# A change to a kernel

A Trainium2 kernel in raw Bass. Each change is traced through the code before it is run; then its result is given, and at the end why.

## The kernel

This version passes the check below. Parts that the changes do not touch are left out, as marked.

~~~python
import concourse.bass as bass
from concourse import mybir
from contextlib import ExitStack
class Chain:
    def __init__(self, engine, sem, base=0):
        self.engine, self.sem, self.base, self.n = engine, sem, base, 0
    def link(self, instruction):
        self.n += 1
        instruction.then_inc(self.sem, 1)
        self.engine.wait_ge(self.sem, self.base + self.n)
def reuse(engine, sem, n):
    if not (isinstance(n, int) and n == 0):
        engine.wait_ge(sem, n)
def at(k, each, offset):
    return k * each + offset
# ... lines 16 to 25 left out
def gnn_kernel(nc, x, src, dst, edge, W1, b1, g1, be1, W2, b2, g2, be2, W3, b3, eps1, out):
# ... lines 27 to 32 left out
    ds = bass.ds
    P = 128
    NODES, D = x.shape
    EDGES = edge.shape[0]
    EPS = 1e-5
    TG = 5
    EG = TG * P
    S = 5
    G = EDGES // EG
    SB = G // S
    WIN = 48
    NW = -(-NODES // WIN)
    HC = TG * D
    NP = 125
    NT = NODES // NP
    CT = 4
    CN = CT * NP
    PT = S * CT
    PIECES = NT // PT
    CHUNKS = NT // CT
    TABLE_POOL = 3 * NODES // 4
    BODY = 4 * S
    BODIES = G // BODY
# ... lines 56 to 61 left out
    x_v = x.rearrange("(p t) c -> p t c", p=NP)
# ... lines 63 to 65 left out
    counts_dram = nc.dram_tensor("counts_scratch", (NODES,), fp32, kind="Internal").ap()
    shares_dram = nc.dram_tensor("shares_scratch", (NODES,), fp32, kind="Internal").ap()
# ... lines 68 to 70 left out
    ctx = ExitStack()
    with ctx:
        def sb(where, name, shape, dt=fp32):
            return where.enter_context(nc.sbuf_tensor(name, shape, dt))
        in_use = []
        def sem(name):
            in_use.append(nc.alloc_semaphore(name))
            return in_use[-1]
        def sems(name):
            return [sem(f"{name}{s}") for s in range(S)]
# ... lines 81 to 84 left out
        steps = ctx.enter_context(nc.semaphore("steps"))
        def carry_wait(engine):
            engine.sem_inc(steps, 1)
        gathered_x = [ctx.enter_context(nc.semaphore(f"gathered_x{s}")) for s in range(2 * S)]
        gathered_x1 = [ctx.enter_context(nc.semaphore(f"gathered_x1{s}")) for s in range(2 * S)]
        gathered_general = ctx.enter_context(nc.semaphore("gathered_general"))
        table = sb(ctx, "table", [P, NODES + WIN])
        x_nodes = sb(ctx, "x_nodes", [NP, NT * D])
        src_idx = sb(ctx, "src_idx", [P, (SB + 1) * S * TG], int32)
        rel5 = sb(ctx, "rel5", [P, G, TG])
        base_all = sb(ctx, "base_all", [P, G])
        base_row = sb(ctx, "base_row", [1, SB, 8], int32)
        idx_ring = sb(ctx, "idx_ring", [P, S, TG], int32)
        ident = sb(ctx, "ident", [P, P])
        halves = sb(ctx, "halves", [P, P])
        window = sb(ctx, "window", [P, WIN])
        flag = sb(ctx, "flag", [1, 1], int32)
# ... lines 102 to 118 left out
        PS = ctx.enter_context(nc.psum_tensor("PS", [P, 8, 512], fp32))
        def banks(first, n, parts, cols):
            return PS[0:parts, first:first + n, :].rearrange("p b c -> p (b c)")[:, 0:cols]
        WORD = 4
        TABLE_AT = 16512
        table_bytes = table[0:D, 0:NODES].bitcast(mybir.dt.uint8)
        x3 = x_nodes[:, :].rearrange("p (t c) -> p t c", c=D)
        table_t = table[:, 0:NODES].rearrange("f (p t) -> f t p", t=NT)
        idx_flat = idx_ring[:, :, :].rearrange("p s j -> p (s j)")
        EVERY = S
        PERIODS = BODY // EVERY
        COPIED_SLOT = EVERY + 4
        BY_DVE, BY_ACT = 4, 3
        STEP = 32
# ... lines 133 to 140 stand in the diff
            return [dve.snap(reg, min_val=0, max_val=NODES - 1) for reg in pair_regs[two]]
# ... lines 142 to 164 left out
        s_x = sem("s_x")
# ... lines 166 to 169 left out
        with ExitStack() as here:
# ... lines 171 to 191 left out
                    def _(sp):
                        sp.dma_start(src_rows[:, :], src_v).then_inc(s_src, 16)
                        sp.dma_start(dst_rows[:, :], dst_v).then_inc(s_dst, 16)
                        sp.dma_start(base_in[:, :], first_v, allow_slow_non_contiguous=True).then_inc(s_first, 16)
                        sp.dma_start(x_nodes[:, :], x_v.rearrange("p t c -> p (t c)")).then_inc(s_x, 16)
                        sp.wait_ge(at_made, 2)
                        sp.dma_start(copied_at_dram, at_rows[:, :, :]).then_inc(copied_at_stored, 16)
# ... lines 199 to 225 left out
                    def _(pe):
                        pe.wait_ge(s_ident, 1)
                        for q in range(S):
                            pe.wait_ge(src_float, q + 1)
                            if q >= 2:
                                pe.wait_ge(pieces_taken, q - 1)
                            turn_indices(pe, q, q, index_tiles(src_rows), pieces_put)
# ... lines 233 to 254 left out
            Z = sb(here, "Z", [P, RING, TG, 2 * D])
# ... lines 256 to 260 left out
            off = sb(here, "off", [P, 1])
# ... lines 262 to 267 stand in the diff
            dst_taken = sem("dst_taken")
# ... lines 269 to 275 left out
            count_added = sem("count_added")
# ... lines 277 to 279 left out
            zt_taken = sem("zt_taken")
            dense_done = sem("dense_done")
# ... lines 282 to 291 left out
            with nc.Block() as block:
                @block.sync
                def _(sp):
                    def body(k, slots):
                        for s in range(slots):
                            if isinstance(k, int) and k == 0 and s == RING:
                                sp.wait_ge(copied_at_stored, 16)
                                for row in range(2):
                                    sp.dma_start(copied_at[row * PERIODS:(row + 1) * PERIODS, :, :],
                                                 copied_at_dram[1:, row, :].rearrange("(k t) p -> t k p", t=PERIODS)
                                                 ).then_inc(copied_at_loaded, 16)
# ... lines 303 to 309 stand in the diff
                        r = g % RING
                        if g >= RING:
# ... lines 312 to 322 stand in the diff
                    for q in range(S):
# ... lines 324 to 339 left out
                    def turn_rows(k, s):
# ... lines 341 to 351 stand in the diff
                        pe.wait_ge(zt_taken, at(k, BODY, s + 1))
                        if ab == 0:
# ... lines 354 to 357 left out
                        if alone:
                            nc.tensor.matmul(PS[D:P, bank, 0:HC], W1_sb[:, :], ZT[:, s % 2, HC:2 * HC],
# ... lines 360 to 377 stand in the diff
                    pe.wait_ge(var_in, 1)
# ... lines 379 to 381 left out
                def _(act):
# ... lines 383 to 386 left out
                    def body(k, slots):
                        for s in range(slots):
                            act.wait_ge(rows_done, at(k, BODY, s + 1))
                            wait_at(act, dense_done, k, BODY, s - 1)
# ... lines 391 to 396 stand in the diff
                    act.dma_start(h_dram[G - 1], h_ring[0:D, 2, :]).then_inc(h_stored[2], 16)
# ... lines 398 to 402 left out
                def _(dve):
# ... lines 404 to 435 left out
                    def one_hot(k, s):
                        wait_at(dve, dense_done, k, BODY, s + 1 - 10)
                        nc.vector.tensor_tensor(
                            hot[:, s // 2 % 5, s % 2, :, :], window[:, :].unsqueeze(1).to_broadcast([P, TG, WIN]),
                            rel5[:, ds(at(k, BODY, s), 1), :].rearrange("p g t -> p (g t)").unsqueeze(2)
# ... lines 441 to 448 stand in the diff
                        for c in range(2):
                            nc.vector.bn_stats(stats[:, ds(at(k, 120, 12 * q + 6 * c), 6)],
                                               PS[:, bank + c, 0:HC]).then_inc(stats_done, 1)
# ... lines 452 to 457 left out
                    def body(k, slots):
                        firsts = {}
                        for q in range(slots // 2):
                            for t in range(-(-2 * q // S), (2 * q + 1) // S + 1):
                                firsts[t] = load_pair_windows(dve, at(k, 4, t), t % 2)
                            one_hot(k, 2 * q + 2)
# ... lines 464 to 469 stand in the diff
                            dve.wait_ge(dense_done, G)
                            nc.vector.bn_stats(stats[:, 6 * (G - 1):6 * G], PS[:, bank, 0:HC]).then_inc(stats_done, 1)
                            count(k, 2 * q, firsts[0])
                            dve.wait_ge(h_stored[q % 5], 32 * k)
                            nc.vector.tensor_scalar(h_ring[0:D, q % 5, :].rearrange("p (c e) -> p c e", c=2),
                                                    PS[0:D, bank:bank + 2, 0:HC], b1c[0:D, :], None,
                                                    ALU.add).then_inc(h_ready, 1)
# ... lines 477 to 482 stand in the diff
                    dve.wait_ge(mean_put, 1)
# ... lines 484 to 496 left out
        def pass_b(here):
            hT = sb(here, "hT", [P, 5, EG])
            mT = sb(here, "mT", [P, 5, EG])
            msg = sb(here, "msg", [P, 5, TG, 2, D])
            hot = sb(here, "hot", [P, 5, 2, TG, WIN])
# ... lines 502 to 504 left out
            rows_dve = sem("rows_dve")
            rows_act = sem("rows_act")
# ... lines 507 to 518 stand in the diff
                        for q in range(slots // 2):
# ... lines 520 to 581 left out
                def _(dve):
# ... lines 583 to 601 left out
                    def body(k, slots):
# ... lines 603 to 610 left out
                        for q in range(slots // 2):
                            pair = (2 * (q - BEHIND), 2 * (q - BEHIND) + 1)
                            one_hot(k, q + 1, 1 if slots < BODY and q + 1 == slots // 2 else 2)
                            load_behind(pair)
# ... lines 615 to 642 stand in the diff
            silu_done = sem("gb_silu_done")
            turned = sem("gb_turned")
            msg_ready = sem("gb_msg_ready")
            hot_ready = sem("gb_hot_ready")
# ... lines 647 to 653 stand in the diff
                def _(sp):
                    with sp.If(sp.value_load(flag[0:1, 0:1], min_val=0, max_val=1) > 0):
                        with sp.Fori(0, G) as g:
                            sp.wait_ge(silu_done, g + 1)
                            sp.dma_start(h_slot[:, :], h_dram[g]).then_inc(h_in, 16)
                @block.scalar
                def _(act):
                    with act.If(act.value_load(flag[0:1, 0:1], min_val=0, max_val=1) > 0):
                        act.sem_inc(silu_done, 1)
                        with act.Fori(0, G) as g:
                            act.wait_ge(h_in, g * 16 + 16)
                            act.wait_ge(turned, g + 1)
                            act.activation(silu_slot[:, :], h_slot[:, :], ACT.Silu, bias=shift_col[0:D, :],
                                           scale=scale_col[0:D, :]).then_inc(silu_done, 1)
# ... lines 668 to 674 stand in the diff
                            pe.wait_ge(silu_done, g + 2)
# ... lines 676 to 682 left out
                            carry_wait(pe)
                            with pe.Fori(0, NW) as w:
# ... lines 685 to 704 stand in the diff
                            outside(dve, chain, cur, rel5[:, ds(g, 1), :].rearrange("p a t -> p (a t)"),
                                    base_all[:, ds(g, 1)], P)
                            carry_wait(dve)
                            with dve.Fori(0, NW) as w:
# ... lines 709 to 714 left out
                                dve.wait_ge(hot_ready, g * NW + w + 1)
                                nc.vector.tensor_scalar(cur[:, 0, :], cur[:, 0, :], -float(WIN), None,
# ... lines 717 to 724 stand in the diff
        def halves_of(put, i):
# ... lines 726 to 744 left out
        def shares_of(var, i):
            return var[:, i * PT:(i + 1) * PT].unsqueeze(2).to_broadcast(wide_z)
# ... lines 747 to 754 stand in the diff
            root = sb(here, "root_n", [D, 1])
            act_ring = sb(here, "act_ring", [D, S, CN])
# ... lines 757 to 773 stand in the diff
# ... lines 774 to 788 left out
# ... lines 789 to 809 stand in the diff
                        else:
                            sp.wait_ge(x1_by_dve, i + 1 - POOL_PIECES)
                        sp.dma_start(x1_v[:, i * PT * D:(i + 1) * PT * D],
                                     x_nodes[:, i * PT * D:(i + 1) * PT * D]).then_inc(x1_stored, 16)
# ... lines 814 to 825 stand in the diff
# ... lines 826 to 832 left out
                    for i in range(POOL_PIECES):
# ... lines 834 to 836 left out
                        nc.gpsimd.tensor_tensor(piece(i), piece(i), shares_of(var_z, i),
# ... lines 838 to 860 stand in the diff
                                pe.wait_ge(h2_ready, (i - 1) * S + s + 1)
                            nc.tensor.matmul(PS[0:D, s, 0:CN].rearrange("f (t p) -> f t p", t=CT),
                                             W2_sb[:, :], table_t[:, ds((i * S + s) * CT, CT), :],
                                             start=True, stop=True).then_inc(h2_put, 1)
# ... lines 865 to 868 left out
                    for i in range(PIECES):
                        if i >= 2:
                            pe.wait_ge(n_z_ready, i - 1)
                        for s in range(S):
                            pe.wait_ge(act_ready[s], i + 1)
                            for t in range(CT):
                                last = nc.tensor.transpose(halves_of(PS, i)[:, s * CT + t, :],
                                                           act_ring[:, s, t * NP:(t + 1) * NP], ident[0:D, 0:D])
# ... lines 877 to 892 stand in the diff
                            carry_wait(act)
                            act.activation(table_t[0:D, ds((i * S + s) * CT, CT), :],
                                           PS[0:D, s, 0:CN].rearrange("f (t p) -> f t p", t=CT),
                                           ACT.Identity, bias=b2c[:, :]).then_inc(h2_ready, 1)
# ... lines 897 to 919 left out
                    deviation(PIECES - 2, PIECES - 1)
# ... lines 921 to 931 stand in the diff
                        nc.vector.tensor_tensor(sums, sums, shares[D:P, n, :], ALU.mult).then_inc(means_done, 1)
                    def turn(i):
                        for s in range(S):
                            k = i * S + s
                            dve.wait_ge(h2_ready, k + 1)
                            nc.vector.bn_stats(stats[:, ds(k * 6, 6)], table_t[0:D, ds(k * CT, CT), :]
                                               ).then_inc(h2_stats, 1)
# ... lines 939 to 970 left out
        with ExitStack() as here:
# ... lines 972 to 975 left out
            SUMS = 4
# ... lines 977 to 980 left out
            dve_copied = sem("dve_copied")
            act_copied = sem("act_copied")
# ... lines 983 to 992 left out
            def by_engine(k, s):
# ... lines 994 to 1011 stand in the diff
                return table_t[0:D, c * CT:(c + 1) * CT, :].rearrange("f (u a) p -> f u a p", a=2)[:, :, odd, :]
            with nc.Block() as block:
                @block.sync
                def _(sp):
                    def load(k, s):
                        wait_at(sp, sum_put, k, BODY, s + 1 - RING)
                        sp.dma_start(E[:, s % RING, :, :], edge_v[at(k, BODY, s)]).then_inc(e_loaded[s % RING], 16)
                    def body(k, slots):
                        for s in range(slots):
                            load(k, s)
                    all_bodies(sp, body)
# ... lines 1023 to 1089 left out
                def _(act):
                    def body(k, slots):
                        for s in range(slots):
                            act.wait_ge(sum_put, at(k, BODY, s + 1))
                            wait_at(act, summed, k, BODY, s + 1 - RING)
# ... lines 1095 to 1103 stand in the diff
                    act.wait_ge(x1T_odd, CHUNKS)
                    act.wait_ge(x1T_even, CHUNKS)
# ... lines 1106 to 1108 left out
                def _(dve):
# ... lines 1110 to 1120 left out
                    def body(k, slots):
                        for s in range(slots):
                            if s % S == 0:
                                load_windows(dve, at(k, 4, s // S))
                                firsts = windows_of_turn(dve)
                            if not (slots < BODY and s + AHEAD >= slots):
# ... lines 1127 to 1135 stand in the diff
                    nc.vector.tensor_scalar(W3T[0:D, :], W3T[0:D, :], eps1c[0:D, :], None, ALU.mult)
# ... lines 1137 to 1160 left out
                def _(sp):
                    with sp.If(sp.value_load(flag[0:1, 0:1], min_val=0, max_val=1) > 0):
                        with sp.Fori(0, G) as g:
                            sp.wait_ge(msg_ready, g + 1)
                            sp.dma_start(E[:, :, :], edge_v[g]).then_inc(e_in, 16)
# ... lines 1166 to 1177 left out
                def _(act):
                    with act.If(act.value_load(flag[0:1, 0:1], min_val=0, max_val=1) > 0):
                        act.sem_inc(msg_ready, 1)
                        with act.Fori(0, G) as g:
                            act.wait_ge(sum_in, g + 1)
                            act.wait_ge(added, g * NW + 1)
                            act.activation(msg[:, :, :], E[:, :, :], ACT.Relu).then_inc(msg_ready, 1)
# ... lines 1185 to 1246 left out
                def _(sp):
                    for i in range(PIECES):
                        sp.wait_ge(y_ready, i + 1)
                        sp.dma_start(out_v[:, i * PT * D:(i + 1) * PT * D],
                                     x_nodes[:, i * PT * D:(i + 1) * PT * D]).then_inc(y_stored, 16)
                    sp.wait_ge(y_stored, 16 * PIECES)
                @block.tensor
                def _(pe):
                    for i in range(PIECES):
                        if i >= 2:
                            pe.wait_ge(biased, i - 1)
                        for t in range(PT):
                            last = nc.tensor.matmul(halves_of(PS, i)[:, t, :], table_t[:, i * PT + t, :], W3T[:, :],
                                                    start=True, stop=True)
                        last.then_inc(lin_put, 1)
# ... lines 1262 to 1321 left out
~~~

## The check

Each version is built for the chip and then run in the instruction-level simulator with its race detector on. The run must end, and the outputs must be finite and agree with the reference within bounds. A version can fail by a data race, a semaphore race, a deadlock, NaN or inf, wrong values, a read of memory that it has not written, or a refusal by the build. The simulator fills memory that was never written with NaN and refuses most reads of bytes that still belong to an earlier tile.

## Change 1, to the kernel above

~~~diff
--- before.py
+++ after.py
@@ -133,8 +133,33 @@
         copied_at = sb(ctx, "copied_at", [2 * PERIODS, BODIES, P], int32)
         copied_at_stored = ctx.enter_context(nc.semaphore("copied_at_stored"))
         copied_at_loaded = ctx.enter_context(nc.semaphore("copied_at_loaded"))
+        counts_out = ctx.enter_context(nc.semaphore("counts_out"))
+        shares_out = ctx.enter_context(nc.semaphore("shares_out"))
         copied_at_dram = nc.dram_tensor("copied_at_scratch", (SB, 2, P), int32, kind="Internal").ap()
         COPIED = [g for g in range(COPIED_SLOT, G, EVERY)]
+        def copy_rows(engine, kind, row, k, T, step, copy, to, copied):
+            row = PERIODS * row + T
+            _, columns = nc.values_load_multi_w_load_instructions(
+                copied_at[row:row + 1, ds(at(k, 1, 0), 1), step * STEP:(step + 1) * STEP].rearrange("o a n -> o (a n)"),
+                [kind], min_val=TABLE_AT, max_val=TABLE_AT + WORD * (NODES - 1),
+                skip_runtime_bounds_check_because="src holds numbers of nodes")
+            for n, column in enumerate(columns):
+                last = copy(to[:, T % 2, step * STEP + n:step * STEP + n + 1].bitcast(mybir.dt.uint8),
+                            table_bytes[:, ds(column - TABLE_AT, WORD)])
+            if step == P // STEP - 1:
+                last.then_inc(copied, 1)
+        def by_act(to, of):
+            return nc.scalar.activation(to, of, ACT.Copy)
+        def by_dve(to, of):
+            return nc.vector.tensor_copy(to, of)
+        def outside(dve, chain, cur, rel, base, parts):
+            one = cur[:, 1, :]
+            chain.link(nc.vector.tensor_scalar(cur[:, 0, :], rel, 0.0, None, ALU.is_lt))
+            chain.link(nc.vector.tensor_scalar(one, rel, float(WIN - 1), None, ALU.is_gt))
+            chain.link(nc.vector.tensor_tensor(cur[:, 0, :], cur[:, 0, :], one, ALU.add))
+            chain.link(nc.vector.tensor_scalar(one, rel, base, 1.0, ALU.add, ALU.add))
+            chain.link(nc.vector.tensor_tensor(cur[:, 0, :], cur[:, 0, :], one, ALU.mult))
+            chain.link(nc.vector.tensor_scalar(cur[:, 0, :], cur[:, 0, :], -1.0, None, ALU.add))
         window_regs = [nc.vector.alloc_register(f"window_reg{s}") for s in range(S)]
         pair_regs = [[nc.vector.alloc_register(f"window_reg_{two}_{s}") for s in range(S)] for two in range(2)]
         def pair_windows(dve, two):
@@ -262,6 +287,37 @@
             var = sb(here, "var", [P, 1])
             ones_bf = sb(here, "ones_bf", [P, D], bf16)
             hot = sb(here, "hot_a", [P, 5, 2, TG, WIN], bf16)
+            rows_dve = sb(here, "a_rows_by_dve", [D, 2, P])
+            rows_act = sb(here, "a_rows_by_act", [D, 2, P])
+            hot_out = sb(here, "hot_outside", [P, TG, WIN], bf16)
+            cur_out = sb(here, "cur_outside", [P, 2, TG])
+            A_COPIED_SLOT = BODY + 4
+            TURN_FROM = 2
+            dve_copied = sem("a_dve_copied")
+            act_copied = sem("a_act_copied")
+            x_put = sem("a_x_put")
+            x_ready = sem("a_x_ready")
+            sums_zeroed = sem("sums_zeroed")
+            counts_done = sem("counts_done")
+            ga_hot_ready = sem("ga_hot_ready")
+            ga_summed = sem("ga_summed")
+            ga_added = sem("ga_added")
+            ga_moved_on = sem("ga_moved_on")
+            ga_chain = sem("ga_chain")
+            def by_engine(k, s):
+                return s % EVERY == COPIED_SLOT % EVERY and not (isinstance(k, int) and k * BODY + s < A_COPIED_SLOT)
+            def copied_count(k, s):
+                return at(k, PERIODS, (s - COPIED_SLOT % EVERY) // EVERY - (PERIODS - 1))
+            def chunks_of(k, s):
+                if not (isinstance(k, int) and k == 0):
+                    return ()
+                return [c for c in (2 * (s - TURN_FROM), 2 * (s - TURN_FROM) + 1) if 0 <= c < CHUNKS]
+            def xT_put(c, odd):
+                return PS[odd * D:(odd + 1) * D, 1 + 2 * (c % 2), P:P + 2 * NP].rearrange("f (u p) -> f u p", p=NP)
+            def xT_rows(c, odd):
+                return table_t[0:D, c * CT:(c + 1) * CT, :].rearrange("f (u a) p -> f u a p", a=2)[:, :, odd, :]
+            def copies_in_turn(k, s):
+                return EVERY * (PERIODS - 1) <= s if isinstance(k, int) and k == 0 else k is not BODIES
             dst_float = sem("dst_float")
             first_float = sem("first_float")
             dst_put = sem("dst_put")
@@ -303,7 +359,9 @@
                             wait_at(sp, rows_done, k, BODY, s + 1 - RING)
                             sp.dma_start(Z[:, s % RING, :, D:2 * D], edge_v[at(k, BODY, s)]).then_inc(e_loaded[s % RING], 16)
                     all_bodies(sp, body)
-                    sp.wait_ge(s_x, 16)
+                    sp.wait_ge(counts_done, 1)
+                    sp.dma_start(counts_dram.rearrange("(o n) -> o n", o=1), table[D:D + 1, 0:NODES]).then_inc(counts_out, 16)
+                    sp.wait_ge(sums_zeroed, 1)
                 @block.gpsimd
                 def _(pool):
                     for g in range(G):
@@ -312,11 +370,15 @@
                             pool.wait_ge(rows_done, g + 1 - RING)
                             carry_wait(pool)
                         for j in range(TG):
+                            if g >= A_COPIED_SLOT and g in COPIED and j in (BY_DVE, BY_ACT):
+                                continue
                             n = g * TG + j
                             nc.gpsimd.indirect_dma_start(
                                 out=Z[:, r, j, 0:D], out_offset=None, in_=x,
                                 in_offset=bass.IndirectOffsetOnAxis(ap=src_idx[:, n:n + 1], axis=0)
                             ).then_inc(gathered[r], 16)
+                    pool.wait_ge(counts_out, 16)
+                    nc.gpsimd.memset(table[D:P, :], 0.0).then_inc(sums_zeroed, 1)
                 @block.tensor
                 def _(pe):
                     pe.wait_ge(dst_float, 1)
@@ -341,11 +403,38 @@
                         r = s % RING
                         wait_at(pe, zt_taken, k, BODY, s - 1)
                         pe.wait_ge(e_loaded[r], at(k, 32, 16 * (s // RING) + 16))
-                        pe.wait_ge(gathered[r], at(k, 32 * TG, 16 * TG * (s // RING) + 16 * TG))
+                        put = banks(2 * (s % 2), 2, P, EG)
+                        own = (BY_DVE, BY_ACT) if by_engine(k, s) else ()
+                        for j, copied, rows in ((BY_DVE, dve_copied, rows_dve), (BY_ACT, act_copied, rows_act)):
+                            if j in own:
+                                pe.wait_ge(copied, copied_count(k, s))
+                                nc.tensor.matmul(put[0:D, j * P:(j + 1) * P], ident[0:D, 0:D],
+                                                 rows[:, s // EVERY % 2 ^ 1, :], start=True, stop=True)
+                                nc.tensor.matmul(put[D:P, j * P:(j + 1) * P], Z[:, r, j, D:2 * D], ident[:, :],
+                                                 start=True, stop=True)
+                        pe.wait_ge(gathered[r], gathered_by(k, s))
                         for j in range(TG):
-                            last = nc.tensor.transpose(banks(2 * (s % 2), 2, P, EG)[:, j * P:(j + 1) * P],
-                                                       Z[:, r, j, :], ident[:, :])
+                            if j not in own:
+                                last = nc.tensor.transpose(put[:, j * P:(j + 1) * P], Z[:, r, j, :], ident[:, :])
                         last.then_inc(rows_done, 1)
+                    def gathered_by(k, s):
+                        if s % EVERY != COPIED_SLOT % EVERY:
+                            return at(k, 32 * TG, 16 * TG * (s // RING) + 16 * TG)
+                        if isinstance(k, int):
+                            g = k * BODY + s
+                            return sum(48 if c >= A_COPIED_SLOT else 16 * TG for c in range(g % RING, g + 1, RING))
+                        return at(k, 2 * 48, 48 * (s // RING + 1) + 2 * (16 * TG - 48))
+                    def turn_x(k, s):
+                        for c in chunks_of(k, s):
+                            if c >= 2:
+                                pe.wait_ge(x_ready, 2 * (c - 1))
+                            else:
+                                pe.wait_ge(s_x, 16)
+                            for u in range(2):
+                                last = nc.tensor.transpose(PS[:, 1 + 2 * (c % 2), P + u * NP:P + (u + 1) * NP],
+                                                           x_nodes[:, (4 * c + 2 * u) * D:(4 * c + 2 * u + 2) * D],
+                                                           ident[0:NP, 0:NP])
+                            last.then_inc(x_put, 1)
                     def dense(k, s, alone):
                         q, ab = s // 2, s % 2
                         bank = 4 + 2 * (q % 2)
@@ -360,18 +449,31 @@
                                              start=True, stop=True)
                         pe.wait_ge(hot_ready, at(k, BODY, s + 1))
                         for j in range(TG):
-                            last = nc.tensor.matmul(PS[0:D, bank + ab, HC:HC + WIN], ones_bf[:, :],
+                            last = nc.tensor.matmul(PS[D:P, bank + ab, HC:HC + WIN], ones_bf[:, :],
                                                     hot[:, q % 5, ab, j, :], start=(j == 0), stop=(j == TG - 1))
                         last.then_inc(dense_done, 1)
                     def body(k, slots):
                         for s in range(slots):
                             if not (slots < BODY and s == slots - 1):
                                 turn_rows(k, s + 1)
+                            turn_x(k, s)
                             dense(k, s, slots < BODY and s == slots - 1)
                     turn_rows(0, 0)
                     all_bodies(pe, body)
                     pe.wait_ge(count_added, G)
                     pe.wait_ge(h_ready, PAIRS + 1)
+                    with pe.If(pe.value_load(flag[0:1, 0:1], min_val=0, max_val=1) > 0):
+                        pe.sem_inc(ga_summed, 1)
+                        with pe.Fori(0, G) as g:
+                            pe.wait_ge(ga_moved_on, g * NW + 1)
+                            carry_wait(pe)
+                            with pe.Fori(0, NW) as w:
+                                pe.wait_ge(ga_hot_ready, g * NW + w + 1)
+                                pe.wait_ge(ga_added, g * NW + w + 1)
+                                for j in range(TG):
+                                    last = nc.tensor.matmul(PS[D:P, 1, 0:WIN], ones_bf[:, :], hot_out[:, j, :],
+                                                            start=(j == 0), stop=(j == TG - 1))
+                                last.then_inc(ga_summed, 1)
                     pe.wait_ge(mean_in, 1)
                     nc.tensor.matmul(PS[:, 6, 0:1], halves[:, :], moments[:, 0:1], start=True,
                                      stop=True).then_inc(mean_put, 1)
@@ -391,6 +493,16 @@
                             act.activation(ZT[:, s % 2, :], banks(2 * (s % 2), 2, P, EG), ACT.Copy).then_inc(zt_taken, 1)
                             if s % 2 == 1 and not (isinstance(k, int) and k == 0 and s == 1):
                                 store(k, s // 2 - 1)
+                            for c in chunks_of(k, s):
+                                act.wait_ge(x_put, c + 1)
+                                for odd in range(2):
+                                    act.activation(xT_rows(c, odd), xT_put(c, odd), ACT.Copy).then_inc(x_ready, 1)
+                            if slots == BODY and s % EVERY < P // STEP and copies_in_turn(k, s):
+                                if isinstance(k, int) and s == EVERY * (PERIODS - 1):
+                                    act.wait_ge(x_ready, 2 * CHUNKS)
+                                    act.wait_ge(copied_at_loaded, 32)
+                                copy_rows(act, mybir.EngineType.Activation, 1, k, s // EVERY, s % EVERY, by_act, rows_act,
+                                          act_copied)
                     all_bodies(act, body)
                     store(BODIES, 1)
                     act.wait_ge(h_ready, PAIRS + 1)
@@ -441,8 +553,19 @@
                             .to_broadcast([P, TG, WIN]), ALU.is_equal).then_inc(hot_ready, 1)
                     def count(k, s, firsts):
                         wait_at(dve, count_added, k, BODY, s)
-                        nc.vector.tensor_tensor(table[0:D, ds(firsts[s % S], WIN)], table[0:D, ds(firsts[s % S], WIN)],
-                                                PS[0:D, 4 + s % 4, HC:HC + WIN], ALU.add).then_inc(count_added, 1)
+                        nc.vector.tensor_tensor(table[D:P, ds(firsts[s % S], WIN)], table[D:P, ds(firsts[s % S], WIN)],
+                                                PS[D:P, 4 + s % 4, HC:HC + WIN], ALU.add).then_inc(count_added, 1)
+                    def copy_steps(k, q):
+                        steps = P // STEP * PERIODS
+                        for n in range(q * steps * 2 // BODY, (q + 1) * steps * 2 // BODY):
+                            T, step = n // (P // STEP), n % (P // STEP)
+                            if isinstance(k, int):
+                                if T < PERIODS - 1:
+                                    continue
+                                if step == 0:
+                                    dve.wait_ge(x_ready, 2 * CHUNKS)
+                                    dve.wait_ge(copied_at_loaded, 32)
+                            copy_rows(dve, mybir.EngineType.DVE, 0, k, T, step, by_dve, rows_dve, dve_copied)
                     def pair(k, q, firsts):
                         bank = 4 + 2 * (q % 2)
                         dve.wait_ge(dense_done, at(k, BODY, 2 * q + 2))
@@ -464,6 +587,8 @@
                             pair(k, q, firsts)
                             if 2 * q + 3 < slots or slots == BODY:
                                 one_hot(k, 2 * q + 3)
+                            if slots == BODY:
+                                copy_steps(k, q)
                         if slots < BODY:
                             q = slots // 2
                             bank = 4 + 2 * (q % 2)
@@ -477,6 +602,32 @@
                     one_hot(0, 0)
                     one_hot(0, 1)
                     all_bodies(dve, body)
+                    dve.wait_ge(count_added, G)
+                    with dve.If(dve.value_load(flag[0:1, 0:1], min_val=0, max_val=1) > 0):
+                        dve.sem_inc(ga_added, 1)
+                        dve.sem_inc(ga_moved_on, 1)
+                        with dve.Fori(0, G) as g:
+                            chain = Chain(dve, ga_chain, g * 6)
+                            dve.wait_ge(ga_moved_on, g * NW + 1)
+                            outside(dve, chain, cur_out, rel5[:, ds(g, 1), :].rearrange("p a t -> p (a t)"),
+                                    base_all[:, ds(g, 1)], P)
+                            carry_wait(dve)
+                            with dve.Fori(0, NW) as w:
+                                dve.wait_ge(ga_summed, g * NW + w + 1)
+                                dve.wait_ge(ga_moved_on, g * NW + w + 1)
+                                nc.vector.tensor_tensor(
+                                    hot_out[:, :, :], window[:, :].unsqueeze(1).to_broadcast([P, TG, WIN]),
+                                    cur_out[:, 0, :].unsqueeze(2).to_broadcast([P, TG, WIN]),
+                                    ALU.is_equal).then_inc(ga_hot_ready, 1)
+                                dve.wait_ge(ga_hot_ready, g * NW + w + 1)
+                                nc.vector.tensor_scalar(cur_out[:, 0, :], cur_out[:, 0, :], -float(WIN), None,
+                                                        ALU.add).then_inc(ga_moved_on, 1)
+                                dve.wait_ge(ga_summed, g * NW + w + 2)
+                                dve.wait_ge(ga_added, g * NW + w + 1)
+                                nc.vector.tensor_tensor(table[D:P, ds(w * WIN, WIN)], table[D:P, ds(w * WIN, WIN)],
+                                                        PS[D:P, 1, 0:WIN], ALU.add).then_inc(ga_added, 1)
+                        dve.wait_ge(ga_added, G * NW + 1)
+                    dve.sem_inc(counts_done, 1)
                     chain = Chain(dve, a_chain)
                     dve.wait_ge(stats_done, G)
                     nc.vector.bn_aggr(moments[:, :], stats[:, :]).then_inc(mean_in, 1)
@@ -507,12 +658,22 @@
             hot_ready = sem("hot_ready")
             summed = sem("summed")
             added = sem("added")
+            counts = sb(here, "counts", [NP, NT])
+            counts_in = sem("counts_in")
+            shares_made = sem("shares_made")
+            count_chain = sem("count_chain")
             DVE_TILES = 2
             BEHIND = 2
             def turned_rows(q, by_act):
                 bank, tiles = 2 * (q % 2) + by_act, TG - DVE_TILES if by_act else DVE_TILES
                 return PS[:, bank, 0:tiles * P].rearrange("p (j a c) -> p j a c", j=tiles, a=2)
             with nc.Block() as block:
+                @block.gpsimd
+                def _(pool):
+                    pool.dma_start(counts[:, :], counts_dram.rearrange("(p t) -> p t", p=NP)).then_inc(counts_in, 16)
+                    pool.wait_ge(shares_made, 1)
+                    pool.dma_start(shares_dram.rearrange("(p t) -> p t", p=NP), counts[:, :]).then_inc(shares_out, 16)
+                    pool.wait_ge(shares_out, 16)
                 @block.sync
                 def _(sp):
                     def body(k, slots):
@@ -615,28 +776,27 @@
                             add_behind(pair[0])
                             take(k, q, 2)
                             add_behind(pair[1])
+                            if isinstance(k, int) and k == 0 and q == 5:
+                                make_shares()
                         if slots < BODY:
                             last = range(2 * (slots // 2 - BEHIND), slots)
                             take(k, slots // 2, 1)
                             load_behind(last)
                             for s in last:
                                 add_behind(s)
+                    def make_shares():
+                        chain = Chain(dve, count_chain)
+                        dve.wait_ge(counts_in, 16)
+                        chain.link(nc.vector.tensor_scalar(counts[:, :], counts[:, :], 1.0, None, ALU.max))
+                        nc.vector.reciprocal(counts[:, :], counts[:, :]).then_inc(shares_made, 1)
                     one_hot(0, 0, 2)
                     all_bodies(dve, body)
         with ExitStack() as here:
             pass_b(here)
-        def outside(dve, chain, cur, rel, base, parts):
-            one = cur[:, 1, :]
-            chain.link(nc.vector.tensor_scalar(cur[:, 0, :], rel, 0.0, None, ALU.is_lt))
-            chain.link(nc.vector.tensor_scalar(one, rel, float(WIN - 1), None, ALU.is_gt))
-            chain.link(nc.vector.tensor_tensor(cur[:, 0, :], cur[:, 0, :], one, ALU.add))
-            chain.link(nc.vector.tensor_scalar(one, rel, base, 1.0, ALU.add, ALU.add))
-            chain.link(nc.vector.tensor_tensor(cur[:, 0, :], cur[:, 0, :], one, ALU.mult))
-            chain.link(nc.vector.tensor_scalar(cur[:, 0, :], cur[:, 0, :], -1.0, None, ALU.add))
         with ExitStack() as here:
             h_slot = sb(here, "h_slot", [D, EG])
             silu_slot = sb(here, "silu_slot", [D, EG])
-            msg = sb(here, "msg_g", [P, TG, 2 * D])
+            msg = sb(here, "msg_g", [P, TG, D])
             hot = sb(here, "hot_g", [P, TG, WIN])
             cur = sb(here, "cur_g", [P, 2, TG])
             h_in = sem("gb_h_in")
@@ -647,7 +807,6 @@
             summed = sem("gb_summed")
             added = sem("gb_added")
             moved_on = sem("gb_moved_on")
-            ones_set = sem("gb_ones_set")
             gb_chain = sem("gb_chain")
             with nc.Block() as block:
                 @block.sync
@@ -668,7 +827,6 @@
                 @block.tensor
                 def _(pe):
                     with pe.If(pe.value_load(flag[0:1, 0:1], min_val=0, max_val=1) > 0):
-                        pe.wait_ge(ones_set, 1)
                         pe.sem_inc(turned, 1)
                         pe.sem_inc(summed, 1)
                         with pe.Fori(0, G) as g:
@@ -685,20 +843,19 @@
                                 pe.wait_ge(hot_ready, g * NW + w + 1)
                                 pe.wait_ge(added, g * NW + w + 1)
                                 for j in range(TG):
-                                    last = nc.tensor.matmul(PS[:, 1, 0:WIN], msg[:, j, :], hot[:, j, :],
+                                    last = nc.tensor.matmul(PS[D:P, 1, 0:WIN], msg[:, j, :], hot[:, j, :],
                                                             start=(j == 0), stop=(j == TG - 1))
                                 last.then_inc(summed, 1)
                 @block.vector
                 def _(dve):
                     with dve.If(dve.value_load(flag[0:1, 0:1], min_val=0, max_val=1) > 0):
-                        nc.vector.memset(msg[:, :, 0:D], 1.0).then_inc(ones_set, 1)
                         dve.sem_inc(added, 1)
                         dve.sem_inc(moved_on, 1)
                         dve.sem_inc(msg_ready, 1)
                         with dve.Fori(0, G) as g:
                             chain = Chain(dve, gb_chain, g * 6)
                             dve.wait_ge(turned, g + 2)
-                            nc.vector.tensor_copy(msg[:, :, D:2 * D],
+                            nc.vector.tensor_copy(msg[:, :, :],
                                                   PS[:, 2, 0:HC].rearrange("p (t c) -> p t c", c=D)
                                                   ).then_inc(msg_ready, 1)
                             dve.wait_ge(moved_on, g * NW + 1)
@@ -717,8 +874,8 @@
                                                         ALU.add).then_inc(moved_on, 1)
                                 dve.wait_ge(summed, g * NW + w + 2)
                                 dve.wait_ge(added, g * NW + w + 1)
-                                nc.vector.tensor_tensor(table[:, ds(w * WIN, WIN)], table[:, ds(w * WIN, WIN)],
-                                                        PS[:, 1, 0:WIN], ALU.add).then_inc(added, 1)
+                                nc.vector.tensor_tensor(table[D:P, ds(w * WIN, WIN)], table[D:P, ds(w * WIN, WIN)],
+                                                        PS[D:P, 1, 0:WIN], ALU.add).then_inc(added, 1)
         wide_z = [NP, PT, D]
         def piece(i):
             return x3[:, i * PT:(i + 1) * PT, :]
@@ -747,8 +904,6 @@
         clear_semaphores()
         with ExitStack() as here:
             QUARTER = NODES // 4
-            x_ring = sb(here, "x_ring", [NP, S, CT, D])
-            counts = sb(here, "counts", [NP, NT])
             shares = sb(here, "shares", [P, 4, QUARTER])
             stats = sb(here, "stats_n", [D, CHUNKS * 6])
             moments = sb(here, "moments_n", [D, 2])
@@ -757,17 +912,9 @@
             square = sb(here, "square_n", [NP, 2, PT, D])
             mean_z = sb(here, "mean_z_n", [NP, PT])
             var_z = sb(here, "var_z_n", [NP, NT])
-            x_loaded = sems("x_loaded")
-            x_turned = sems("x_turned")
-            counts_out = sem("counts_out")
-            counts_in = sem("counts_in")
-            shares_made = sem("shares_made")
-            shares_out = sem("shares_out")
             shares_in = [sem(f"shares_in{n}") for n in range(4)]
             means_done = sem("means_done")
             last_mean_done = sem("last_mean_done")
-            count_chain = sem("count_chain")
-            xT_ready = sems("xT_ready")
             h2_put = sem("h2_put")
             h2_ready = sem("h2_ready")
             h2_stats = sem("h2_stats")
@@ -789,21 +936,9 @@
             x1_by_dve = sem("x1_by_dve")
             x1_stored = sem("x1_stored")
             POOL_PIECES = 2
-            def x_rows(i, s, odd):
-                return table_t[0:D, ds((i * S + s) * CT, CT), :].rearrange("f (u a) p -> f u a p", a=2)[:, :, odd, :]
-            def x_put(s, odd):
-                return PS[odd * D:(odd + 1) * D, s, 0:2 * NP].rearrange("f (u p) -> f u p", p=NP)
             with nc.Block() as block:
                 @block.sync
                 def _(sp):
-                    def turn(i):
-                        for s in range(S):
-                            reuse(sp, x_turned[s], i)
-                            sp.dma_start(x_ring[:, s, :, :], x_v[:, ds((i * S + s) * CT, CT), :]
-                                         ).then_inc(x_loaded[s], 16)
-                    turn(0)
-                    with sp.Fori(1, PIECES) as i:
-                        turn(i)
                     for i in range(PIECES):
                         if i < POOL_PIECES:
                             sp.wait_ge(x1_by_pool, i + 1)
@@ -814,12 +949,6 @@
                     sp.wait_ge(x1_stored, 16 * PIECES)
                 @block.gpsimd
                 def _(pool):
-                    pool.dma_start(counts_dram.rearrange("(o n) -> o n", o=1), table[0:1, 0:NODES]).then_inc(counts_out, 16)
-                    pool.wait_ge(counts_out, 16)
-                    pool.dma_start(counts[:, :], counts_dram.rearrange("(p t) -> p t", p=NP)).then_inc(counts_in, 16)
-                    pool.wait_ge(shares_made, 1)
-                    pool.dma_start(shares_dram.rearrange("(p t) -> p t", p=NP), counts[:, :]).then_inc(shares_out, 16)
-                    pool.wait_ge(shares_out, 16)
                     for n in (3, 0, 1, 2):
                         pool.dma_start(shares[D:P, n, :],
                                        shares_dram[n * QUARTER:(n + 1) * QUARTER].partition_broadcast(D)
@@ -838,23 +967,8 @@
                                                 ALU.mult).then_inc(x1_by_pool, 1)
                 @block.tensor
                 def _(pe):
-                    def turn(i):
-                        for s in range(S):
-                            pe.wait_ge(x_loaded[s], i * 16 + 16)
-                            reuse(pe, xT_ready[s], i * 2)
-                            carry_wait(pe)
-                            for u in range(2):
-                                last = nc.tensor.transpose(PS[:, s, u * NP:(u + 1) * NP],
-                                                           x_ring[:, s, 2 * u:2 * u + 2, :].rearrange("p t c -> p (t c)"),
-                                                           ident[0:NP, 0:NP])
-                            last.then_inc(x_turned[s], 1)
-                    turn(0)
-                    with pe.Fori(1, PIECES) as i:
-                        turn(i)
                     pe.wait_ge(means_done, 3)
                     pe.wait_ge(last_mean_done, 1)
-                    for s in range(S):
-                        pe.wait_ge(xT_ready[s], 2 * PIECES)
                     def turn(i):
                         for s in range(S):
                             if not isinstance(i, int):
@@ -877,16 +991,6 @@
                             last.then_inc(act_turned[s], 1)
                 @block.scalar
                 def _(act):
-                    act.wait_ge(counts_out, 16)
-                    def turn(i):
-                        for s in range(S):
-                            act.wait_ge(x_turned[s], i + 1)
-                            carry_wait(act)
-                            for odd in range(2):
-                                act.activation(x_rows(i, s, odd), x_put(s, odd), ACT.Copy).then_inc(xT_ready[s], 1)
-                    turn(0)
-                    with act.Fori(1, PIECES) as i:
-                        turn(i)
                     def turn(i):
                         for s in range(S):
                             act.wait_ge(h2_put, i * S + s + 1)
@@ -921,11 +1025,7 @@
                     deviation(PIECES - 1, PIECES)
                 @block.vector
                 def _(dve):
-                    chain = Chain(dve, count_chain)
                     nc.vector.tensor_scalar(eps1c[:, :], eps_c[:, :], 1.0, None, ALU.add)
-                    dve.wait_ge(counts_in, 16)
-                    chain.link(nc.vector.tensor_scalar(counts[:, :], counts[:, :], 1.0, None, ALU.max))
-                    nc.vector.reciprocal(counts[:, :], counts[:, :]).then_inc(shares_made, 1)
                     for n in range(3):
                         sums = table[D:P, n * QUARTER:(n + 1) * QUARTER]
                         dve.wait_ge(shares_in[n], 16)
@@ -994,18 +1094,6 @@
                 return s % EVERY == COPIED_SLOT % EVERY and not (isinstance(k, int) and k * BODY + s < COPIED_SLOT)
             def copied_count(k, s):
                 return at(k, PERIODS, (s - COPIED_SLOT % EVERY) // EVERY)
-            def copy_rows(engine, kind, row, k, s, copy, to, copied):
-                T = s // EVERY
-                step = s % EVERY
-                row = PERIODS * row + T
-                _, nodes = nc.values_load_multi_w_load_instructions(
-                    copied_at[row:row + 1, ds(at(k, 1, 0), 1), step * STEP:(step + 1) * STEP].rearrange("o a n -> o (a n)"),
-                    [kind], min_val=TABLE_AT, max_val=TABLE_AT + WORD * (NODES - 1), skip_runtime_bounds_check_because="src holds numbers of nodes")
-                for n, node in enumerate(nodes):
-                    last = copy(to[:, T % 2, step * STEP + n:step * STEP + n + 1].bitcast(mybir.dt.uint8),
-                                table_bytes[:, ds(node - TABLE_AT, WORD)])
-                if step == P // STEP - 1:
-                    last.then_inc(copied, 1)
             def x1_put(c, odd):
                 return PS[odd * D:(odd + 1) * D, c % S, 0:2 * NP].rearrange("f (u p) -> f u p", p=NP)
             def x1_rows(c, odd):
@@ -1095,9 +1183,8 @@
                             act.activation(msg[:, s % RING, :, :].rearrange("p t c -> p (t c)"), PS[:, s % SUMS, 0:HC],
                                            ACT.Relu).then_inc(msg_ready, 1)
                             if slots == BODY and s % EVERY < P // STEP:
-                                copy_rows(act, mybir.EngineType.Activation, 1, k, s, by_act, rows_act, act_copied)
-                    def by_act(to, of):
-                        return act.activation(to, of, ACT.Copy)
+                                copy_rows(act, mybir.EngineType.Activation, 1, k, s // EVERY, s % EVERY, by_act, rows_act,
+                                          act_copied)
                     for c in range(CHUNKS):
                         act.wait_ge(x1_turned, c + 1)
                         act.activation(x1_rows(c, 0), x1_put(c, 0), ACT.Copy).then_inc(x1T_even, 1)
@@ -1127,9 +1214,7 @@
                                 one_hot(k, s + AHEAD)
                             add(k, s, firsts[s % S])
                             if slots == BODY and s % EVERY < P // STEP:
-                                copy_rows(dve, mybir.EngineType.DVE, 0, k, s, by_dve, rows_dve, dve_copied)
-                    def by_dve(to, of):
-                        return nc.vector.tensor_copy(to, of)
+                                copy_rows(dve, mybir.EngineType.DVE, 0, k, s // EVERY, s % EVERY, by_dve, rows_dve, dve_copied)
                     for c in range(CHUNKS):
                         dve.wait_ge(x1_turned, c + 1)
                         nc.vector.tensor_copy(x1_rows(c, 1), x1_put(c, 1)).then_inc(x1T_odd, 1)
~~~

### Trace

1. Hunks in order.
- H1: new ctx semaphores `counts_out`, `shares_out`; `copy_rows`, `by_act`, `by_dve`, `outside` hoisted.
- H2: pass A gains `rows_dve`, `rows_act`, `hot_out`, `cur_out`, new semaphores and index helpers.
- H3/H4: SP stores counts from `table[D:D+1]`. Pool skips tiles 3 and 4 of copied groups, then zeroes `table[D:P]`.
- H5/H6: PE builds the skipped tiles by matmul; `turn_x` transposes x into banks 1 and 3; counts move to partitions D:P; the fallback loop is added.
- H7/H8/H9: ACT evacuates x and copies rows; DVE counts into `table[D:P]`, copies rows, and gets the fallback.
- Pass B: counts to shares on Pool and DVE.
- General branch: `msg` loses its ones half.
- Node pass: x turning and count work removed.
- Pass C: `copy_rows` takes T and step.

2. Gather counts. The factors 32 and 16 per use give RING = 10 for BODY = 20. Ring 4 sees g=4 (80), g=14 (80), g=24 (48), totalling 208. `at(k, 2 * 48, 48 * (s // RING + 1) + 2 * (16 * TG - 48))` at k=1, s=4 gives 96+48+64 = 208. For s=14 the sum is 256 and the formula gives 96+96+64 = 256. Ring 9 gives the same with g=9, 19, 29. Three indirect DMAs per copied group make 48. The counts agree.

3. Which row is copied when? `copied_at_dram[1:, ...]` makes (k,T) serve g = 9+20k+5T. The first pass A copy is k=0, T=3, so g=24, and `copied_count(1,4)` = 4+0-3 = 1. Next k=1, T=0 is g=29, and the count is 4+1-3 = 2. Buffer side: T=3 writes side 1, and PE reads `s // EVERY % 2 ^ 1` = 1 at s=4; T=0 writes 0, and s=9 reads 0. These match.

4. Can a copy overwrite a side still being read? The previous user of T's side is g = 20k+5T-1. ACT starts T at s=5T after `rows_done` ≥ 20k+5T+1, which is later. On DVE the steps are 1.6 per q: T=0 starts at q=0, T=1 at q=3, T=2 at q=5, T=3 at q=8, after `dense_done` of 20k+2, +8, +12, +18. PE has turned those older groups by then, since turn_rows(s+1) precedes dense(s). No overwrite.

5. Does a copy arrive too late and lock PE? DVE finishes T=0 at q=2 (needs dense 20k+6), and PE needs it at slot 9, before dense 8. T=1 is done at q=4 (+10) for slot 14; T=2 at q=7 (+16) for slot 19, before dense 18; T=3 at q=9 (+20) for slot 4 of the next body. ACT finishes T at s=5T+3. No cycle.

6. Operand shapes of the replacement matmuls. `ident[0:D,0:D]` with `rows` [64,128] gives [64,128] at partitions 0:64. `Z[:, r, j, D:2*D]` [128,64] with ident gives [64,128] at 64:128. Tile 3 is columns 384:512 of the first bank and tile 4 is columns 0:128 of the second. Each output stays within one bank.

7. x layout: chunk c, u transposes nodes t=4c+2u and 4c+2u+1 to partitions 0:64 and 64:128; `xT_rows(c, odd)` takes t=4c+2u+odd. Correct. ACT's copies in body 0 wait for `x_ready` 2*CHUNKS at s=15. ACT itself has served c ≤ 27 by then, so this holds for CHUNKS ≤ 28; NODES is not printed.

8. Now the PSUM place of x. `turn_x` writes `PS[:, 1 + 2 * (c % 2), P + u * NP:...]`, columns 128:378 of banks 1 and 3. `banks(2 * (s % 2), 2, P, EG)` covers 640 columns: for even s all of bank 0 and columns 0:128 of bank 1; for odd s bank 2 and columns 0:128 of bank 3. The columns are disjoint but the banks are shared. Is ACT kept out of bank 1 while PE writes x there?

9. Trip s=2. PE runs turn_rows(0,3), whose `wait_at(pe, zt_taken, k, BODY, s - 1)` asks `zt_taken` ≥ 2, so ACT's copies of slots 0 and 1 are done. It writes banks 2 and 3. Then turn_x(0,2) with c=0 waits only `s_x` ≥ 16 and writes bank 1. Meanwhile ACT, released by `rows_done` ≥ 3, which PE raised one iteration earlier, reads slot 2 from banks 0 and 1. The wait for that read, `pe.wait_ge(zt_taken, at(k, BODY, s + 1))`, stands in `dense`, after `turn_x`. Nothing orders the two.

10. Trip s=3. For c=2, `x_ready` ≥ 2 clears chunk 0, and bank 1 is idle. For c=3, `x_ready` ≥ 4 clears chunk 1; ACT's next compute read is slot 3, banks 2 and 3, while PE writes bank 3. `zt_taken` ≥ 4 has not been waited on. The opposite direction is open too: turn_rows(0,4) writes bank 1 after `zt_taken` ≥ 3, while ACT can be reading chunk 0 from bank 1, since that read comes after its third `zt_taken`. PE's dense(0,2) in turn s=2 also asks of ACT only `zt_taken` ≥ 3.

11. Do different quadrants save it? Both sides use all 128 partitions (`PS[:, ...]` and `banks(..., P, EG)`), and the chunk reads use 64 partitions that the row transposes also write. The Trainium skill's PSUM page states that a TensorE write and a ScalarE read of one bank and quadrant at once collide even at disjoint columns. Slot 2 and slot 3 are both exposed.

12. Remaining places. Counts: `counts_done` follows the last count add, SP's store leads to `counts_out`, then Pool's memset, then `sums_zeroed`; ordered, and SBUF is legal for Pool. `make_shares` chains the max before the reciprocal, after `counts_in`; Pool stores after `shares_made`. `counts` is [NP,NT] in both views. Count operands are all at D:P. The fallback primes `ga_summed`, `ga_added` and `ga_moved_on` with one each; its waits match the increments. `flag`, the first zeroing of `table` and the pass A space total lie in lines left out. The removed `x_turned` and `xT_ready` waits go with their producers.

13. Weighing: indices, counts and buffer sides hold. The one open place is body 0, where the x transposes share banks 1 and 3 with ACT's reads without order, from slot 2 on. The data columns are disjoint, so values would stay right in a run that looks only at bytes; a detector that looks at banks would stop at this first. The forecast is a data race by PSUM bank conflict, with a sizeable chance that byte-wise checking lets it through.

Verdict before the run: it fails with a data race (chance of passing: 42 in 100).

### Result

The version failed with a data race.

~~~text
PsumBankConflict: PSUM bank conflict (core 0): Activation READ(PS) and the earlier PE WRITE(PS) both use PSUM bank 1, partitions 0-31, and nothing orders them: the earlier instruction is PE instruction #90 and engine Activation is only synchronized with PE instructions through #76.
Prior Instruction I-10373 :  PE Matmult out=[dt.float32@PS_set+765:[[4096, 128], [1, 125]]] in=[dt.float32@ident_set:[[128, 125], [1, 125]], dt.float32@x_nodes_set+128:[[6400, 125], [1, 128]]] start_tensor_calc=True stop_tensor_calc=True is_transpose=True tile_size=(128, 128) tile_position=(0, 0)  update:S[a_x_put]++1
Current Instruction I-11361 : ACT Activation wait:S[dense_done]>=1 out=[dt.float32@ZT_set:[[1280, 128], [1, 640]]] in=[dt.float32@PS_set:[[4096, 128], [1, 640]], 0, 1, 0] func=ActivationFunctionType.Copy  update:S[zt_taken]++1
~~~

## Trying a fix

Step 9 found this. PE #90, I-10373 at offset 765, is chunk 0's second transpose in bank 1; Activation's I-11361, slot 2's 640-column read, knows PE only through #76. A repair must order both directions, step 10's reverse one included.

~~~diff
--- before.py
+++ after.py
@@ -455,8 +455,10 @@
                     def body(k, slots):
                         for s in range(slots):
+                            for c in chunks_of(k, s - 1):
+                                pe.wait_ge(x_ready, 2 * (c + 1))
                             if not (slots < BODY and s == slots - 1):
                                 turn_rows(k, s + 1)
+                            dense(k, s, slots < BODY and s == slots - 1)
                             turn_x(k, s)
-                            dense(k, s, slots < BODY and s == slots - 1)
                     turn_rows(0, 0)
                     all_bodies(pe, body)
~~~

With turn_x after dense, zt_taken of s + 1 precedes the x writes, and ACT's x_put wait keeps slot s + 1's read behind them. The new x_ready waits hold turn_rows off banks 1 and 3 until the last trip's chunks are read. No cycle shows: ACT raises zt_taken before it asks for x_put. Unprinted bank waits in dense, with the counts now on D:P, and later passes may hide a second fault; that risk is moderate. Chance of passing: 77 in 100.

The patched version passed the check.

The pass confirms both directions in the simulator; the patched version was not run on a chip. The patch cures the fault. It gives up the overlap of the x transposes with ACT's read of the same slot. The `x_ready` waits ask for both chunks, though `turn_rows` next writes only one of their banks, so a little order is spare. No run tested the move or the `x_ready` waits alone. The waits in `dense` that stand in left-out lines remain unseen.

## Why change 1 failed

The deciding rule is the Trainium skill's on PSUM: a TensorE write and a ScalarE read in one bank and quadrant collide even at disjoint columns. Before the change, x was turned in the node pass, guarded by `xT_ready` and `x_turned`, while banks 1 and 3 of pass A carried rows and no x, the rows under `zt_taken` and `rows_done`. A chip would be harmed when the two overlap in time: status 1004 and wrong data read (not run).

The trace in hindsight. The forecast was right, and step 9 decided it. The message closes step 13's doubt whether checking goes by bytes or by banks: it goes by banks. It also closes step 7's condition of at most 28 chunks: the row of 6400 elements in `x_nodes` gives NT = 100, so CHUNKS = 25. Step 10's further openings, slot 3 in bank 3 and `turn_rows(0, 4)` against the read of chunk 0, were not reached by the failing run. The patched version has neither: `turn_x` now follows the `zt_taken` wait in `dense`, and the `x_ready` waits before `turn_rows` close the reverse direction. Step 1 lists the DVE fallback under H9, where it stands in the tenth hunk. Step 2 infers RING from printed factors, and step 3's row mapping rests partly on left-out index code.

To carry over. When new PE work is placed in spare columns of PSUM banks that another engine evacuates, check the waits in both directions for each bank and quadrant that both engines touch, and check that each wait stands before the access that it must hold back rather than in a later routine.
